# A change to a kernel

A Trainium2 kernel in raw Bass. Each change is traced through the code before it is run; then its result is given, and at the end why.

## The inputs

From the reference program:

~~~python
kernel_name = 'mk_adj_preln_d4_adj_128_d39bb3'
~~~

The reference program's inputs, by name, type and shape:

~~~text
x: float32 [8192, 128]
adj: float32 [8192, 8192]
L0_gnn_t: float32 [1]
L0_gnn_alpha: float32 [1]
L0_gnn_W: float32 [128, 128]
L0_gnn_b: float32 [128]
L1_gnn_W: float32 [128, 128]
L2_gnn_W: float32 [128, 128]
L2_gnn_b: float32 [128]
L3_gnn_W: float32 [128, 128]
L3_gnn_b: float32 [128]
~~~

## The kernel

This version passes the check below. Parts that the changes do not touch are left out, as marked.

~~~python
import concourse.bass as bass
from concourse import mybir
from contextlib import ExitStack
P = 128
TPG = 4
GROUP = TPG * P
PIECE = 512
SLOTS = 4
TOPK = 32
PREFIX = 64
NEAR = 4
# ... lines 12 to 17 stand in the diff
BURST = 2
NAT = 4
CT = 4
SGG = 2
LN_EPS = 1e-5
fp32 = mybir.dt.float32
u32 = mybir.dt.uint32
u16 = mybir.dt.uint16
u8 = mybir.dt.uint8
# ... lines 27 to 30 left out
AX = mybir.AxisListType
# ... lines 32 to 34 left out
class Steps:
    def __init__(self, engine, semaphore, carrier):
        self.engine, self.semaphore, self.carrier = engine, semaphore, carrier
        self.base, self.turn, self.per, self.k = 0, None, 0, 0
    def value(self, k):
        return self.base + k if self.turn is None else self.turn * self.per + (self.base + k)
    def mark(self, instruction):
        instruction.then_inc(self.semaphore, 1)
        self.k += 1
        return self.k
    def settle(self, k=None, tell=None):
        self.engine.wait_ge(self.semaphore, self.value(self.k if k is None else k))
        if tell is not None:
            self.engine.sem_inc(tell, 1)
        elif self.turn is not None:
            self.engine.sem_inc(self.carrier, 1)
    def link(self, instruction, tell=None):
        self.mark(instruction)
        self.settle(tell=tell)
    def enter(self, turn, per):
        self.base, self.turn, self.per, self.k = self.base + self.k, turn, per, 0
    def leave(self, turns):
        assert self.k == self.per, (self.k, self.per)
        self.base, self.turn, self.k = self.base + turns * self.per, None, 0
def build(nc, x, adj, alpha, w0, b0, w1, w2, b2, w3, b3, out):
    N = x.shape[0]
    NT = N // P
    NG = NT // TPG
    NPC = N // PIECE
    BPP = PIECE // P
    NP = NT // 2
    K4 = NPC // SLOTS
    NSG = NG // SGG
    TSG = TPG * SGG
    SGW = GROUP * SGG
    CHUNKS = NT // CT
# ... lines 71 to 77 stand in the diff
    EARLY = 6
    PARTS = [(0, 3), (3, 6), (6, 8)]
    DONE = [(0, 16), (16, 32), (32, 48), (48, 56), (56, 64)]
    PAIRS = NG * NP
    NPIECES = NG * NPC
    NKEY = 3
# ... lines 84 to 91 left out
    HEAD = PREFIX + 1
    table = nc.dram_tensor("h_table", (HEAD + N, P), fp32).ap()
# ... lines 94 to 99 left out
    with ctx:
        def sb(name, shape, dt=fp32):
            return ctx.enter_context(nc.sbuf_tensor(name, shape, dt))
# ... lines 103 to 106 left out
        X = sb("X", [P, NT, P])
        HB = sb("HB", [P, NT, ROW])
        H = HB[:, :, 0:P]
        GR = sb("GR", [P, NT, ROW])
        G = GR[:, :, 0:P]
        AGG = H
        D = sb("D", [P, 9 * 1024])
        PIECES = sb("PIECES", [P, max(SLOTS * TPG * PIECE, N)])
        ATS = sb("ATS", [P, NAT, 2 * GROUP])
        AT = [ATS[:, i, :] for i in range(NAT)]
        HT = sb("HT", [P, 2, GROUP])
# ... lines 118 to 123 left out
        W = [sb(f"W{i}", [P, P]) for i in range(4)]
        bias = sb("bias", [P, 3, P])
        alph = sb("alph", [P, 2])
        IDXN = sb("IDXN", [P, NT, 1 + NEAR_OWN], u16)
# ... lines 128 to 134 stand in the diff
            aside[0] += n
            assert aside[0] <= PIECE
            return iota[:, aside[0] - n:aside[0]]
        keep = [later(TPG * FAR_POOL).rearrange("p (r k) -> p r k", r=TPG) for _ in range(2)]
        over = later(6 * FAR_POOL).rearrange("p (a k) -> p a k", a=6)
        fidx_row = later(TOPK)
        OWNM = sb("OWNM", [P, NT])
# ... lines 142 to 151 left out
        s4 = sb("s4", [P, 14, TPG])
        f8 = sb("f8", [P, 8])
        fidx = sb("fidx", [P, TOPK], u32)
        pfxn = sb("pfxn", [HEAD, P])
        nothing = sb("nothing", [P, FAR_OWN])
        no_key = sb("no_key", [P, FAR_POOL])
# ... lines 158 to 164 stand in the diff
                  for i in range(SLOTS)]
        slot_v = [PIECES[:, i * 2 * SGW:(i + 1) * 2 * SGW].rearrange("p (h y) -> p h y", h=SGG)
                  for i in range(SLOTS)]
        def block_of(i, b, r):
            at = i * 2 * SGW + (r // TPG) * 2 * GROUP + b * GROUP + (r % TPG) * P
            return PIECES[:, at:at + P]
        SQ = D[:, 0:N].rearrange("p (t f) -> p t f", f=P)
# ... lines 172 to 190 stand in the diff
        flat = ATS[:, :, :].rearrange("p i x -> p (i x)")
        GB = flat.rearrange("p (g r f) -> p g r f", r=TPG, f=P)
        Hc = [flat[:, i * CT * ROW:(i + 1) * CT * ROW].rearrange("p (t f) -> p t f", f=ROW) for i in range(2)]
        far_pools = [far_pool, flat[:, 2 * CT * ROW:2 * CT * ROW + FAR_POOL * P].rearrange("p (k f) -> p k f", f=P)]
        KEPT = 2 * GROUP // P
        far_kept = HT[:, :, :].rearrange("p b x -> p (b x)").rearrange("p (k f) -> p k f", f=P)
        gmax, pmax = agg4[:, 0, :], agg4[:, 1, :]
# ... lines 198 to 200 left out
        at = [0]
# ... lines 202 to 213 left out
        top = part(TPG * 16).rearrange("p (r k) -> p r k", r=TPG)
# ... lines 215 to 219 left out
        KEY = [part(TPG * PIECE).rearrange("p (r x) -> p r x", r=TPG) for _ in range(NKEY)]
# ... lines 221 to 242 left out
        def acc(i, r):
            return banks[i][r // 3][:, (r % 3) * ROW:(r % 3 + 1) * ROW]
        def acc_rows(i, n):
            count = SPANS[n][1] - SPANS[n][0]
# ... lines 247 to 266 left out
        carrier = {e: sem(f"carrier_{e}") for e in ("dve", "act", "pe", "sp", "pool")}
# ... lines 268 to 292 left out
        piece_multiplied = sem("piece_multiplied")
# ... lines 294 to 306 left out
        head_stored = sem("head_stored")
        table_stored = [sem(f"table_stored{s}") for s in range(NSG)]
# ... lines 309 to 313 left out
        early_own_gathered = sem("early_own_gathered")
        early_pool_gathered = sem("early_pool_gathered")
        late_gathered = sem("late_gathered")
        pool_kept = sem("pool_kept")
        pool_reduced = sem("pool_reduced")
        merged = sem("merged")
        rested = sem("rested")
# ... lines 321 to 327 left out
        tiles_made = sem("tiles_made")
        sums_added = sem("sums_added")
# ... lines 330 to 344 left out
        FULL_N = 16 * (OWN_N + NEAR_POOL)
# ... lines 346 to 355 left out
        def _(sp):
            for c, rows in enumerate(ROWS_IN):
                sp.dma_start(X[:, rows, :], x_v[:, rows, :]).then_inc(x_loaded[c], 16)
            def general_rows():
                sp.wait_ge(ctl_ready, 1)
                any_general = sp.value_load(CTL[0:1, 3, 0:1], min_val=0, max_val=1)
                with sp.If(any_general > 0):
                    with sp.Fori(0, NT) as t:
                        general = sp.value_load(CTL[0:1, 2, bass.ds(t, 1)], min_val=0, max_val=1)
                        sp.wait_ge(row_used, t + 1)
                        sp.sem_inc(carrier["sp"], 1)
                        with sp.If(general > 0):
                            sp.dma_start(D[:, 0:N], adj_rows[bass.ds(t, 1), :, :]).then_inc(row_loaded, 16)
                        with sp.Else():
                            sp.dma_start(D[0:16, 0:8], adj_rows[0, 0:16, 0:8]).then_inc(row_loaded, 16)
# ... lines 371 to 374 left out
            for n in range(NPIECES):
                if n >= SLOTS:
# ... lines 377 to 379 left out
                    if (n - SLOTS) % NPC == 0:
                        sp.wait_ge(heads_seen, (n - SLOTS) // NPC + 1)
                sp.dma_start(pieces[n % SLOTS], adj_v[n // NPC, n % NPC, :, :, :]).then_inc(piece_loaded[n % SLOTS], 16)
            def load_wide(q, s, k):
                sp.wait_ge(piece_multiplied, q + 1)
                sp.dma_start(slot_v[q % SLOTS], turned_v[s, k, :, :, :]).then_inc(piece_loaded[q % SLOTS], 16)
            for i in range(NAT):
                sp.wait_ge(pair_stored[i], STORED // NSG)
# ... lines 388 to 393 left out
            for s in range(NSG):
                for i in range(NAT):
                    sp.wait_ge(pair_stored[i], STORED * (s + 1) // NSG)
# ... lines 397 to 405 left out
            for k, (first, end) in enumerate(DONE):
                sp.wait_ge(x_done, k + 1)
                sp.dma_start(out_v[:, first:end, :], X[:, first:end, :]).then_inc(s_out, 16)
            sp.wait_ge(s_out, 16 * len(DONE))
        @block.gpsimd
        def _(pool):
# ... lines 412 to 421 left out
            pool.memset(nothing[:, :], float(PREFIX)).then_inc(extra_constants, 1)
# ... lines 423 to 444 left out
            def gather(slot, rows, index, done, inc):
                pool.indirect_dma_start(slot, None, rows, bass.IndirectOffsetOnAxis(ap=index, axis=0)).then_inc(done, inc)
# ... lines 447 to 457 stand in the diff
                        rest(so_far, k)
                    gather(ring[:, k, :], rows, index[:, k:k + 1], done, 16)
            def pool_gathers(ring, rows, index, n, cuts, done, so_far, held):
                def leaf(count):
                    most = ring.shape[1]
                    for k in range(count):
                        if so_far is not NO_REST and (held + k) % BURST == 0:
                            rest(so_far, held + k)
                        share = most * (k + 1) // count - most * k // count
                        gather(ring[:, k, :], rows, index[:, k:k + 1], done, 16 * share)
                    if so_far is not NO_REST and rests(held + count, held + most):
                        pool.sem_inc(rested, rests(held + count, held + most))
                if len(cuts) == 1:
                    leaf(cuts[0])
                    return
                with pool.If(n < cuts[0] + 1):
                    leaf(cuts[0])
                with pool.Else():
                    pool_gathers(ring, rows, index, n, cuts[1:], done, so_far, held)
            def near_gathers(q, n, staged, so_far):
                par = q % 2
                pool.wait_ge(idx_staged, staged)
                pool.sem_inc(carrier["pool"], 1)
# ... lines 481 to 483 left out
            def far_gathers(g, n, staged, free, so_far):
                par = g % 2
                pool.wait_ge(idx_staged, staged)
                pool.sem_inc(carrier["pool"], 1)
                own_gathers(far_own[par], table, idx_own[par], far_own_gathered[par], so_far)
                pool.wait_ge(far_pool_free, free)
                pool.sem_inc(carrier["pool"], 1)
                pool_gathers(far_pools[par], table, idx_pool[par], n, FAR_CUTS, far_pool_gathered[par],
                             so_far, OWN_F)
            pool.wait_ge(ctl_ready, 1)
# ... lines 494 to 500 stand in the diff
                    near_gathers(k, n, i * 2 + (k + 1), i * (2 * RESTS_N) + k * RESTS_N)
            n = pool.value_load(CTL[0:1, 0, NG - 1:NG], min_val=1, max_val=NEAR_POOL)
            near_gathers(NG - 2, n, NG - 1, (NG - 2) * RESTS_N)
            NEAR_RESTS = (NG - 1) * RESTS_N
            for s in range(SGG, LATE):
                pool.wait_ge(table_stored[s], 16)
            n = pool.value_load(CTL[0:1, 1, 0:1], min_val=1, max_val=FAR_POOL)
            pool.wait_ge(idx_staged, NG)
# ... lines 509 to 515 stand in the diff
            with pool.If(any_general > 0):
                with pool.Fori(0, NT) as t:
                    pool.wait_ge(extra_staged, t + 1)
                    pool.sem_inc(carrier["pool"], 1)
                    for k in range(TOPK):
                        gather(extra[:, k, :], table, idx_extra[:, k:k + 1], extra_gathered[k % 2], 16)
                    for i in range(2):
                        pool.wait_ge(extra_gathered[i], t * (8 * TOPK) + 8 * TOPK)
                        pool.sem_inc(carrier["pool"], 1)
                pool.wait_ge(extra_reduced, NT)
# ... lines 526 to 539 stand in the diff
            pe.wait_ge(ident_ready, 4)
            nc.tensor.transpose(psX[:, 0:P], wnat[:, 0, :], ident[:, :])
            nc.tensor.transpose(psX[:, P:2 * P], wnat[:, 1, :], ident[:, :]).then_inc(weights_transposed, 1)
            def turn_h0(u):
                for c, (first, _) in enumerate(PARTS_IN):
# ... lines 545 to 548 left out
                for r in range(TPG):
                    last = nc.tensor.transpose(psT[u % 2][:, r * P:(r + 1) * P], H[:, u * TPG + r, :], ident[:, :])
                last.then_inc(h0_turned, 1)
            def project_h0(u):
# ... lines 553 to 555 left out
                for r in range(TPG):
                    last = nc.tensor.matmul((psX, psY)[u % 2][:, r * P:(r + 1) * P], HT[:, u % 2, r * P:(r + 1) * P],
                                            W[0][:, :], start=True, stop=True)
                last.then_inc(h0_out, 1)
# ... lines 560 to 568 left out
            def turn_pair(K):
# ... lines 570 to 574 left out
                for b in range(2):
                    x0 = h * 2 * P + b * P
                    for r in range(TPG):
                        last = nc.tensor.transpose(psT[h][:, b * GROUP + r * P:b * GROUP + (r + 1) * P],
                                                   pieces[n % SLOTS][:, r, x0:x0 + P], ident[:, :])
                    last.then_inc(pair_transposed, 1)
            def add_pair(K):
# ... lines 582 to 584 left out
                for b in range(2):
                    j = 2 * k + b
                    pe.wait_ge(pair_copied, 2 * K + b + 1)
                    for r in range(TPG):
                        last = nc.tensor.matmul(sum4(r), AT[K % NAT][:, b * GROUP + r * P:b * GROUP + (r + 1) * P],
                                                HB[:, j, :], start=(j == 0 and r % 2 == 0),
                                                stop=(j == NT - 1 and r % 2 == 1))
                last.then_inc(pair_used, 1)
            def turn_h1(u, b):
# ... lines 594 to 598 left out
                for r in range(TPG):
                    last = nc.tensor.transpose(psX[:, r * P:(r + 1) * P], G[:, u * TPG + r, :], ident[:, :])
                last.then_inc(pj_turned, 1)
            def project_h1(u, b):
# ... lines 603 to 605 left out
                for r in range(TPG):
                    last = nc.tensor.matmul((psX if b < len(PREPS) - 1 else psY)[:, r * P:(r + 1) * P], HT[:, u % 2, r * P:(r + 1) * P], W[1][:, :],
                                            start=True, stop=True)
                last.then_inc(pj_out, 1)
# ... lines 610 to 624 left out
            def turn_h2(u):
                pe.wait_ge(h2_ready, u + 1)
                pe.wait_ge(pj_copied, UNITS + u)
                for r in range(TPG):
                    last = nc.tensor.transpose(psX[:, r * P:(r + 1) * P], AGG[:, u * TPG + r, :], ident[:, :])
                last.then_inc(pj_turned, 1)
            def project_h2(u):
# ... lines 632 to 635 left out
                for r in range(TPG):
                    last = nc.tensor.matmul(psY[:, r * P:(r + 1) * P], HT[:, u % 2, r * P:(r + 1) * P], W[2][:, :],
                                            start=True, stop=True)
                last.then_inc(pj_out, 1)
            def turn_prefix():
                pe.wait_ge(pj_taken, UNITS + 1)
                pe.wait_ge(pj_copied, UNITS + SGG)
                nc.tensor.transpose(psX[:, 0:PREFIX], AGG[0:PREFIX, 0, :], ident[0:PREFIX, 0:PREFIX])\
                    .then_inc(prefix_t, 1)
            def turn_prefix_back():
                pe.wait_ge(pj_taken, UNITS + SGG)
                pe.wait_ge(prefix_scanned, 1)
                nc.tensor.transpose(psY[0:PREFIX, P:2 * P], pfx[:, 1, :], ident[:, :]).then_inc(prefix_n, 1)
            def turned_pass():
                pe.wait_ge(pair_copied, 2 * PAIRS)
                pe.wait_ge(agg_copied, NG)
                for s in range(NSG):
                    for k in range(NP):
# ... lines 654 to 661 left out
                        for b in range(2):
                            j = 2 * k + b
                            for r in range(TSG):
                                last = nc.tensor.matmul(acc(s % 2, r), block_of(q % SLOTS, b, r),
                                                        GR[:, j, :], start=(j == 0 and opens(r)),
                                                        stop=(j == NT - 1 and closes(r)))
                        last.then_inc(piece_multiplied, 1)
# ... lines 669 to 686 left out
                for u in range(2 * (NSG - 1), 2 * NSG):
                    turn_h2(u)
                    project_h2(u)
            def span_half(i, j, par, h, kk):
                slot = 2 * h + kk
                pe.wait_ge(piece_loaded[slot], i * (16 * NSG) + j * 16 + (par * 8 * NSG + loaded(PIECES_L1)))
# ... lines 693 to 701 stand in the diff
                with pe.Fori(0, NSG // 2) as j:
# ... lines 703 to 714 stand in the diff
                    into = psX[:, :]
                    pe.wait_ge(pj_copied, 2 * UNITS + u)
                else:
                    into = psT[u % 2][:, 0:GROUP]
                    pe.wait_ge(pj_copied, 2 * UNITS + u - 1)
                    pe.wait_ge(sums_added, CHUNKS * NSG + 2)
                for r in range(TPG):
                    last = nc.tensor.transpose(into[:, r * P:(r + 1) * P], AGG[:, u * TPG + r, :], ident[:, :])
                last.then_inc(pj_turned, 1)
            def project_out(u):
                pe.wait_ge(pj_copied, 2 * UNITS + u + 1)
                into = psY[:, :] if u < EARLY else halves[u % 2]
# ... lines 727 to 730 left out
                for r in range(TPG):
                    last = nc.tensor.matmul(into[:, r * P:(r + 1) * P], HT[:, u % 2, r * P:(r + 1) * P], W[3][:, :],
                                            start=True, stop=True)
                last.then_inc(pj_out, 1)
            def last_chunk():
                i, par = CHUNKS // 2 - 1, 1
                pe.wait_ge(tiles_made, CHUNKS * CT)
# ... lines 738 to 744 stand in the diff
                        if turn >= 0:
                            turn_out(turn)
                project_out(EARLY - 1)
# ... lines 748 to 752 left out
            pe.sem_inc(piece_multiplied, SLOTS)
            pe.sem_inc(sums_added, 2)
# ... lines 755 to 760 left out
        def _(act):
# ... lines 762 to 808 left out
            def copy_sums(g):
# ... lines 810 to 812 left out
                for h in range(2):
                    t = g * TPG + 2 * h
                    nc.scalar.activation(RS[:, t:t + 2], sum4_rows(h)[:, :, P], ACT.Copy)
                    last = nc.scalar.activation(agg4[:, 2 * h:2 * h + 2, :], sum4_rows(h)[:, :, 0:P], ACT.Copy,
                                                scale=alph[:, 0:1])
                last.then_inc(agg_copied, 1)
# ... lines 819 to 882 left out
            def take_sums(s):
# ... lines 884 to 889 left out
                for n, (first, end) in enumerate(SPANS):
                    ts = slice(s * TSG + first, s * TSG + end)
                    nc.scalar.activation(DEN[:, ts], acc_rows(s % 2, n)[:, :, P], ACT.Copy)
                    last = nc.scalar.activation(AGG[:, ts, :], acc_rows(s % 2, n)[:, :, 0:P], ACT.Copy)
# ... lines 894 to 1054 left out
        def _(dve):
# ... lines 1056 to 1061 left out
            def tell_act(n=1):
                asked[0] += n
                dve.sem_inc(for_act, n)
# ... lines 1065 to 1120 left out
            def see_head(g):
# ... lines 1122 to 1124 left out
                pk.mark(v.tensor_reduce(small_of(g)[:, least_of(g), :], pieces[n % SLOTS][:, :, 0:PREFIX], AX.X,
                                        ALU.min))
                pk.settle(tell=heads_seen)
            def pick(g):
                found = cand[g % 2]
# ... lines 1130 to 1137 stand in the diff
                for r in range(TPG):
                    pk.mark(v.tensor_tensor_scan(zcum[:, r, :], ones, zero[g % 2][:, r, :], 0.0, ALU.mult, ALU.add))
                pk.mark(v.tensor_scalar(sp[:, 5, :], sp[:, least_of(g), :], 0.0, None, ALU.is_lt))
                pk.settle()
                yield
                pk.mark(v.tensor_tensor(kf.rearrange("p (k e) -> p k e", e=8), cf.rearrange("p (k e) -> p k e", e=8),
                                        base.unsqueeze(2).to_broadcast([P, TPG * NPC, 8]), ALU.add))
# ... lines 1145 to 1185 left out
                pk.mark(v.tensor_copy(POOLN[:, g, :], pooln[:, 0:NEAR_POOL]))
                pk.mark(v.tensor_copy(POOLF[:, g, :], poolf[:, 0:FAR_POOL]))
                pk.mark(v.tensor_reduce(s4[:, 9, :], pos[:, near, :, :].rearrange("p c r e -> p r c e"), AX.XY, ALU.add))
                pk.mark(v.tensor_reduce(sp[:, 8, :], pos[:, far, :, :].rearrange("p c r e -> p r c e"), AX.XY, ALU.add))
                pk.settle()
# ... lines 1191 to 1197 stand in the diff
                yield
                pk.mark(v.tensor_reduce(sp[:, 3, :], zcum, AX.X, ALU.add))
                pk.mark(v.scalar_tensor_tensor(s4[:, 4, :], sp[:, 1, :], float(TOPK) - 0.5, s4[:, 4, :], ALU.is_gt, ALU.max))
                pk.mark(v.tensor_reduce(FLAGS[:, 0, g:g + 1], sp[:, 10, :], AX.X, ALU.add))
                pk.mark(v.tensor_reduce(FLAGS[:, 1, g:g + 1], sp[:, 11, :], AX.X, ALU.add))
                pk.mark(v.tensor_tensor(sp[:, 7, :], s4[:, 7, :], sp[:, 8, :], ALU.subtract))
# ... lines 1204 to 1215 left out
                pk.mark(v.scalar_tensor_tensor(sp[:, 9, 0:1], FLAGS[:, 0, g:g + 1], NEAR_POOL + 0.5, sp[:, 9, 0:1],
                                               ALU.is_gt, ALU.max))
                pk.mark(v.scalar_tensor_tensor(topd, top, 0.0, topd, ALU.is_gt, ALU.mult))
                pk.settle()
# ... lines 1220 to 1226 stand in the diff
            def update(g):
                ts = slice(g * TPG, (g + 1) * TPG)
                yield from pause(2)
# ... lines 1230 to 1314 left out
            def adjacency_pass():
                picks, sums, prep = iter(()), iter(()), iter(())
                see_head(0)
                for n in range(NPIECES):
# ... lines 1319 to 1330 left out
                    for h in range(2):
                        dve.wait_ge(keyed, n * TPG + (h + 1) * KROWS)
                        for r in range(h * KROWS, (h + 1) * KROWS):
                            last = v.max(cand[g % 2][:, c, r, :], KEY[n % NKEY][:, r, :])
                        last.then_inc(scanned, 1)
# ... lines 1336 to 1353 left out
            def general_form():
                STEPS = 3 * ROUNDS_ALL + 7
                any_general = dve.value_load(CTL[0:1, 3, 0:1], min_val=0, max_val=1)
                with dve.If(any_general > 0):
                    ge = Steps(dve, general_step, carrier["dve"])
                    with dve.Fori(0, NG) as g:
                        ge.enter(g, STEPS * TPG)
                        for r in range(TPG):
# ... lines 1362 to 1364 left out
                            dve.sem_inc(carrier["dve"], 1)
# ... lines 1366 to 1381 left out
                            with dve.Else():
                                dve.sem_inc(general_step, STEPS)
                                dve.sem_inc(row_used, 1)
            def stage_list(q):
                if q >= 2 * NG:
                    return
                g, par = (q + 1 if q < NG - 1 else 0 if q <= NG else q - NG), q % 2
                near_list = q < NG - 1 or q == NG
                ts = slice(g * TPG, (g + 1) * TPG)
                count = NEAR_POOL if near_list else FAR_POOL
# ... lines 1392 to 1398 stand in the diff
                mark(v.tensor_scalar(empty, key, 0.0, None, ALU.is_equal))
                settle()
                mark(v.tensor_tensor(keep[par][:, 0, 0:count], o1, empty, ALU.add))
                link(v.scalar_tensor_tensor(key, empty, lane[:, 0:1], key, ALU.mult, ALU.add))
                link(v.scalar_tensor_tensor(at_row, o1, -float(STRIDE), key, ALU.mult, ALU.add))
                link(v.scalar_tensor_tensor(at_row, o2, -float(STRIDE), at_row, ALU.mult, ALU.add))
                link(v.scalar_tensor_tensor(at_row, o3, -float(STRIDE), at_row, ALU.mult, ALU.add))
                mark(v.tensor_scalar(idx_pool[par][:, 0:count], at_row, float(PREFIX), None, ALU.add))
                mark(v.tensor_scalar(keep[par][:, 0, 0:count], keep[par][:, 0, 0:count], NOT_HERE, None, ALU.mult))
                mark(v.tensor_scalar(keep[par][:, 3, 0:count], o3, -NOT_HERE, NOT_HERE, ALU.mult, ALU.add))
                link(v.tensor_tensor(o1, o1, o2, ALU.subtract))
                link(v.tensor_tensor(o2, o2, o3, ALU.subtract))
                mark(v.tensor_scalar(keep[par][:, 1, 0:count], o1, -NOT_HERE, NOT_HERE, ALU.mult, ALU.add))
                mark(v.tensor_scalar(keep[par][:, 2, 0:count], o2, -NOT_HERE, NOT_HERE, ALU.mult, ALU.add))
                settle(tell=idx_staged)
            def pool_max(out, ring, kept, mask, n, cuts, done, kept_before):
                def leaf(count):
                    if done:
                        dve.wait_ge(pool_reduced, done)
                    v.tensor_tensor(kept[:, 0:count, :], ring[:, 0:count, :],
                                    mask[:, 0:count].unsqueeze(2).to_broadcast([P, count, P]), ALU.add).then_inc(pool_kept, 1)
                    dve.wait_ge(pool_kept, kept_before + 1)
                    v.tensor_reduce(out, kept[:, 0:count, :].rearrange("p k f -> p f k"), AX.X, ALU.max)\
                        .then_inc(pool_reduced, 1)
# ... lines 1423 to 1429 left out
            def near_group(q):
# ... lines 1431 to 1433 left out
                dve.wait_ge(near_gathered[par], FULL_N * (q // 2 + 1))
# ... lines 1435 to 1437 left out
                dve.sem_inc(carrier["dve"], 1)
                for r in range(TPG):
                    own = near_own[par][:, r * (1 + NEAR_OWN):(r + 1) * (1 + NEAR_OWN), :]
                    mark(v.tensor_reduce(base[:, r, :], own.rearrange("p k f -> p f k"), AX.X, ALU.max))
                for r in range(TPG):
                    pool_max(agg4[:, r, :], near_pool[par], near_kept, keep[par][:, r, :], n, NEAR_CUTS, q * TPG + r,
                             q * TPG + r)
                dve.wait_ge(pool_reduced, (q + 1) * TPG)
                settle()
                link(v.tensor_tensor(base, base, agg4[:, :, :], ALU.max))
                stage_list(q + 2)
# ... lines 1449 to 1482 stand in the diff
                dve.wait_ge(pool_reduced, done + 1)
                dve.sem_inc(carrier["dve"], 1)
                link(v.tensor_tensor(gmax, pmax, AGG[:, r, :], ALU.max))
                v.tensor_tensor(X[:, r, :], X[:, r, :], gmax, ALU.add).then_inc(x_ready, 1)
            def merge_base(g):
                dve.wait_ge(table_stored[g // SGG], 16)
                for r in range(TPG):
                    t = g * TPG + r
                    mark(v.scalar_tensor_tensor(AGG[:, t, :], AGG[:, t, :], OWNM[:, t:t + 1], GB[:, g % GBG, r, :],
                                                ALU.add, ALU.max))
                settle()
            def merge_extra():
                any_general = dve.value_load(CTL[0:1, 3, 0:1], min_val=0, max_val=1)
                with dve.If(any_general > 0):
                    with dve.Fori(0, NT) as t:
                        v.tensor_copy(idx_extra[:, :].unsqueeze(1), IDXG[:, bass.ds(t, 1), :]).then_inc(extra_staged, 1)
                        for i in range(2):
                            dve.wait_ge(extra_gathered[i], t * (8 * TOPK) + 8 * TOPK)
                            dve.sem_inc(carrier["dve"], 1)
# ... lines 1502 to 1504 left out
                        dve.sem_inc(carrier["dve"], 1)
# ... lines 1506 to 1508 left out
                        dve.sem_inc(extra_reduced, 1)
            def far_own_rows(t, count):
                g, par = t // TPG, t // TPG % 2
                if t % TPG == 0:
                    dve.wait_ge(far_own_gathered[par], 16 * OWN_F * ((g + 1) // 2))
                    dve.sem_inc(carrier["dve"], 1)
                for u in range(t, t + count):
                    r = u % TPG
                    own = far_own[par][:, r * FAR_OWN:(r + 1) * FAR_OWN, :]
# ... lines 1518 to 1521 left out
            TURNS = 2 * (-(-FAR_POOL // KEPT))
            def parts_max(t, n, cuts, ring, kept, mask, out, kept_before, reduced_before):
                def leaf(count):
                    turns = -(-count // KEPT)
                    step = reduced_before
                    for k in range(turns):
                        first, end = count * k // turns, count * (k + 1) // turns
                        size = end - first
                        dve.wait_ge(pool_reduced, step)
                        v.tensor_tensor(kept[:, 0:size, :], ring[:, first:end, :],
                                        mask[:, first:end].unsqueeze(2).to_broadcast([P, size, P]), ALU.add)\
                            .then_inc(pool_kept, 1)
                        dve.wait_ge(pool_kept, kept_before + k + 1)
                        v.tensor_reduce(part_max[k], kept[:, 0:size, :].rearrange("p k f -> p f k"), AX.X, ALU.max)\
                            .then_inc(pool_reduced, 1)
                        step += 1
                    for k in range(1, turns):
                        dve.wait_ge(pool_reduced, step)
                        v.tensor_tensor(gmax, gmax, part_max[k], ALU.max).then_inc(pool_reduced, 1)
                        step += 1
                    dve.wait_ge(pool_reduced, step)
                    v.tensor_tensor(out, gmax, AGG[:, t, :], ALU.max).then_inc(pool_reduced, 1)
                    step += 1
                    if turns < TURNS // 2:
                        dve.sem_inc(pool_kept, TURNS // 2 - turns)
                        dve.sem_inc(pool_reduced, reduced_before + TURNS - step)
                if len(cuts) == 1:
                    leaf(cuts[0])
                    return
                with dve.If(n < cuts[0] + 1):
                    leaf(cuts[0])
                with dve.Else():
                    parts_max(t, n, cuts[1:], ring, kept, mask, out, kept_before, reduced_before)
            def far_tile(t):
# ... lines 1556 to 1559 left out
                if r == 0:
                    dve.wait_ge(far_pool_gathered[par], 16 * FAR_POOL * ((g + 1) // 2))
                dve.sem_inc(carrier["dve"], 1)
                parts_max(t, n, FAR_CUTS, far_pools[par], far_kept, keep[par][:, r, :], gmax,
                          NT + t * (TURNS // 2), NT + t * TURNS)
                dve.wait_ge(pool_reduced, NT + (t + 1) * TURNS)
                dve.sem_inc(carrier["dve"], 1)
                v.tensor_tensor(X[:, t, :], X[:, t, :], gmax, ALU.add).then_inc(x_ready, 1)
                if r == TPG - 1:
                    dve.sem_inc(far_pool_free, 1)
# ... lines 1570 to 1573 left out
            def l1_rows(s):
# ... lines 1575 to 1652 left out
                for u in range(2 * first, 2 * end):
                    dve.wait_ge(pj_out, UNITS + u + 1)
                    v.tensor_tensor(AGG[:, u * TPG:(u + 1) * TPG, :], psY[:, :].rearrange("p (r f) -> p r f", f=P),
                                    group_bias(1), ALU.add).then_inc(pj_taken, 1)
                if first == 0:
                    dve.wait_ge(prefix_copied, 1)
# ... lines 1659 to 1664 stand in the diff
                    for at, _ in enumerate(l1_rows(s), 1):
# ... lines 1666 to 1679 stand in the diff
                dve.wait_ge(piece_multiplied, SLOTS + PIECES_L1 + 2 * (m + 1))
                if c:
                    dve.wait_ge(sums_added, m - NSG + 3)
                for n, (first, end) in enumerate(SPANS):
                    sums = GR[:, s * TSG + first:s * TSG + end, :]
                    if c == 0:
                        last = v.tensor_copy(sums, acc_rows(m % 2, n))
                    else:
                        last = v.tensor_tensor(sums, acc_rows(m % 2, n), sums, ALU.add)
                last.then_inc(sums_added, 1)
            def add_own(c):
                dve.wait_ge(tiles_made, (c + 1) * CT)
                dve.wait_ge(sums_added, c * NSG + 3)
# ... lines 1693 to 1696 left out
            dve.sem_inc(row_used, 1)
# ... lines 1698 to 1714 left out
            dve.sem_inc(pass_ready, 1)
# ... lines 1716 to 1724 left out
            dve.sem_inc(flags_ready, 1)
# ... lines 1726 to 1906 left out
~~~

## The check

Each version is built for the chip and then run in the instruction-level simulator with its race detector on. The run must end, and the outputs must be finite and agree with the reference within bounds. A version can fail by a data race, a semaphore race, a deadlock, NaN or inf, wrong values, a read of memory that it has not written, or a refusal by the build. The simulator fills memory that was never written with NaN and refuses most reads of bytes that still belong to an earlier tile. The race detector takes semaphore waits and drains, with what follows from them, as order. Queue order serves between TensorE's matmuls and transposes, except in the row-tile case below; on another engine it does not order a compute instruction's write after an earlier compute instruction's read, whatever the distance. It also counts as data races, when nothing orders them, two engines on one PSUM bank and 32-partition quadrant, reads included; two matmuls from different row tiles of one tiling mode into one bank and quadrant; and two Pool instructions in which different Q7 cores both read or both write the same 16 partitions, the cores being counted from each operand's start partition. A wait on an engine's compute instruction covers its earlier compute instructions. Most reads of SBUF or PSUM bytes last written under another tensor's name are refused, padding included.

## Change 1, to the kernel above

~~~diff
--- before.py
+++ after.py
@@ -12,6 +12,7 @@
 ROUNDS_ALL = TOPK // 8
 NEAR_OWN, NEAR_POOL = 3, 12
 FAR_OWN, FAR_POOL = 6, 22
+LATE_OWN = 2
 NEAR_CUTS = [5, 6, 8, NEAR_POOL]
 FAR_CUTS = [12, 14, 17, FAR_POOL]
 STRIDE = 8320
@@ -71,7 +72,8 @@
     ROW = P + 1
     SPANS = [(0, 3), (3, 6), (6, 8)]
     NEAR_BY = {(2 + k, at): [3 * k + n] for k in range(5) for n, at in enumerate((5, 12, "end"))}
-    LATE = 6
+    LATE = 7
+    LATE_PIECES = (NSG - LATE) * SGW // PIECE
     PREPS = [(0, 3), (3, 6), (6, 9), (9, 12), (12, 16)]
     UNIT_GAP = 12
     BEHIND = 4
@@ -128,7 +130,7 @@
         IDXF = sb("IDXF", [P, NT, FAR_OWN], u16)
         POOLN = sb("POOLN", [P, NG, NEAR_POOL], u16)
         POOLF = sb("POOLF", [P, NG, FAR_POOL], u16)
-        idx_own = [sb(f"idx_own{i}", [P, TPG * FAR_OWN], u32) for i in range(2)]
+        idx_own = [sb(f"idx_own{i}", [P, TPG * (1 + FAR_OWN)], u32) for i in range(2)]
         idx_pool = [sb(f"idx_pool{i}", [P, FAR_POOL], u32) for i in range(2)]
         aside = [0]
         def later(n):
@@ -158,7 +160,6 @@
         IDXG = sb("IDXG", [P, NT, TOPK], u16)
         idx_extra = sb("idx_extra", [P, TOPK], u32)
         tsc = sb("tsc", [P, 2, 6])
-        idle_end = sb("idle_end", [P, 384], u8)
         lane = sb("lane", [P, 1])
         eps_col = sb("eps_col", [P, 1])
         pieces = [PIECES[:, i * TPG * PIECE:(i + 1) * TPG * PIECE].rearrange("p (r x) -> p r x", r=TPG)
@@ -172,19 +173,21 @@
         def slots(first, count):
             return D[:, first * P:(first + count) * P].rearrange("p (k f) -> p k f", f=P)
         OWN_N, OWN_F = TPG * (1 + NEAR_OWN), TPG * FAR_OWN
-        early_own, early_pool = slots(28, OWN_F), slots(6, FAR_POOL)
+        OWN_E, OWN_L = TPG * (1 + FAR_OWN), TPG * LATE_OWN
+        early_own, early_pool = slots(28, OWN_E), slots(6, FAR_POOL)
         early_kept = slots(56, NEAR_POOL)
         late_rows = GR[:, :, :].rearrange("p t f -> p (t f)")
         def late_slots(first, count):
             return late_rows[:, first * P:(first + count) * P].rearrange("p (k f) -> p k f", f=P)
-        late_own, late_pool = late_slots(0, OWN_N), late_slots(OWN_N, NEAR_POOL)
-        late_kept = late_slots(OWN_N + NEAR_POOL, NEAR_POOL)
+        late_own, late_pool = late_slots(0, OWN_L), late_slots(OWN_L, NEAR_POOL)
+        late_kept = late_slots(OWN_L + NEAR_POOL, NEAR_POOL)
         near_own = [slots(i * (OWN_N + NEAR_POOL), OWN_N) for i in range(2)]
         near_pool = [slots(i * (OWN_N + NEAR_POOL) + OWN_N, NEAR_POOL) for i in range(2)]
         near_kept = slots(2 * (OWN_N + NEAR_POOL), NEAR_POOL)
         far_own = [slots(i * (OWN_F + FAR_POOL), OWN_F) for i in range(2)]
         far_pool = slots(OWN_F, FAR_POOL)
         extra = slots(0, TOPK)
+        idle = D[:, 70 * P:70 * P + 96].bitcast(u8)
         pfx = D[:, 71 * P:72 * P].rearrange("p (k f) -> p k f", f=PREFIX)
         FLAGR = D[:, N:N + 3 * NG].rearrange("p (a t) -> p a t", t=NG)
         ctlf = D[0:1, N + 3 * NG:N + 7 * NG].rearrange("p (a t) -> p a t", t=NG)
@@ -447,11 +450,12 @@
             def rests(first, last):
                 return len([k for k in range(first, last) if k % BURST == 0])
             RESTS_N, RESTS_F = rests(0, OWN_N + NEAR_POOL), rests(0, OWN_F + FAR_POOL)
+            RESTS_E = rests(0, OWN_E + FAR_POOL)
             NO_REST = None
             def rest(so_far, held):
                 pool.wait_ge(rested, so_far + (rests(0, held) + 1))
                 pool.sem_inc(carrier["pool"], 1)
-                pool.memset(idle_end[:, :], 0).then_inc(rested, 1)
+                pool.memset(idle, 0).then_inc(rested, 1)
             def own_gathers(ring, rows, index, done, so_far):
                 for k in range(ring.shape[1]):
                     if so_far is not NO_REST and k % BURST == 0:
@@ -494,7 +498,7 @@
             for s in range(SGG):
                 pool.wait_ge(table_stored[s], 16)
             pool.wait_ge(head_stored, 16)
-            pool.memset(idle_end[:, :], 0).then_inc(rested, 1)
+            pool.memset(idle, 0).then_inc(rested, 1)
             with pool.Fori(0, (NG - 2) // 2) as i:
                 for k in range(2):
                     n = pool.value_load(CTL[0:1, 0, bass.ds(i * 2 + (k + 1), 1)], min_val=1, max_val=NEAR_POOL)
@@ -509,7 +513,8 @@
             own_gathers(early_own, early_table, idx_own[1], early_own_gathered, NEAR_RESTS)
             pool.wait_ge(far_pool_free, 1)
             pool_gathers(early_pool, early_table, idx_pool[1], n, FAR_CUTS, early_pool_gathered,
-                         NEAR_RESTS, OWN_F)
+                         NEAR_RESTS, OWN_E)
+            EARLY_RESTS = NEAR_RESTS + RESTS_E
             for s in range(LATE, NSG):
                 pool.wait_ge(table_stored[s], 16)
             any_general = pool.value_load(CTL[0:1, 3, 0:1], min_val=0, max_val=1)
@@ -526,14 +531,14 @@
             n = pool.value_load(CTL[0:1, 0, 0:1], min_val=1, max_val=NEAR_POOL)
             pool.wait_ge(idx_staged, NG + 1)
             own_gathers(late_own, table, idx_own[0], late_gathered, NO_REST)
-            pool_gathers(late_pool, table, idx_pool[0], n, NEAR_CUTS, late_gathered, NO_REST, OWN_N)
+            pool_gathers(late_pool, table, idx_pool[0], n, NEAR_CUTS, late_gathered, NO_REST, OWN_L)
             with pool.Fori(0, (NG - 2) // 2) as i:
                 for k in range(2):
                     n = pool.value_load(CTL[0:1, 1, bass.ds(i * 2 + (k + 1), 1)], min_val=1, max_val=FAR_POOL)
                     far_gathers(k + 1, n, i * 2 + (NG + k + 2), i * 2 + (k + 2),
-                                i * (2 * RESTS_F) + ((k + 1) * RESTS_F + NEAR_RESTS))
+                                i * (2 * RESTS_F) + (k * RESTS_F + EARLY_RESTS))
             n = pool.value_load(CTL[0:1, 1, NG - 1:NG], min_val=1, max_val=FAR_POOL)
-            far_gathers(NG - 1, n, 2 * NG, NG, (NG - 1) * RESTS_F + NEAR_RESTS)
+            far_gathers(NG - 1, n, 2 * NG, NG, (NG - 2) * RESTS_F + EARLY_RESTS)
         @block.tensor
         def _(pe):
             pe.wait_ge(s_load, LOADS)
@@ -693,9 +698,9 @@
                 for b in range(2):
                     jj = 2 * kk + b
                     for r in range(TSG):
-                        last = nc.tensor.matmul(acc(h, r), block_of(slot, b, r), Hc[par][:, jj, :],
+                        last = nc.tensor.matmul(acc(h, r), block_of(slot, b, r), Hc[par % 2][:, jj, :],
                                                 start=(jj == 0 and opens(r)), stop=(jj == CT - 1 and closes(r)))
-                last.then_inc(piece_multiplied, 1)
+                return last
             def chunk_spans(i, par):
                 pe.wait_ge(tiles_made, i * (2 * CT) + (par + 1) * CT)
                 pe.sem_inc(carrier["pe"], 1)
@@ -703,12 +708,25 @@
                     for h in range(2):
                         pe.wait_ge(sums_added, i * (2 * NSG) + j * 2 + (par * NSG + h + 1))
                         for kk in range(2):
-                            span_half(i, j, par, h, kk)
+                            span_half(i, j, par, h, kk).then_inc(piece_multiplied, 1)
             def chunk_products():
+                first_chunk()
                 with pe.Fori(0, CHUNKS // 2 - 1) as i:
-                    for par in range(2):
+                    for par in range(1, 3):
                         chunk_spans(i, par)
-                chunk_spans(CHUNKS // 2 - 1, 0)
+            def first_chunk():
+                pe.wait_ge(tiles_made, CT // 2)
+                pe.wait_ge(sums_added, 1)
+                span_half(0, 0, 0, 0, 0).then_inc(piece_multiplied, 1)
+                pe.wait_ge(sums_added, 2)
+                span_half(0, 0, 0, 1, 0)
+                pe.wait_ge(tiles_made, CT)
+                span_half(0, 0, 0, 0, 1).then_inc(piece_multiplied, 2)
+                span_half(0, 0, 0, 1, 1).then_inc(piece_multiplied, 1)
+                for s in range(2, NSG):
+                    pe.wait_ge(sums_added, s + 1)
+                    for kk in range(2):
+                        span_half(0, s // 2, 0, s % 2, kk).then_inc(piece_multiplied, 1)
             def turn_out(u):
                 pe.wait_ge(out_scaled, u // SGG + 1)
                 if u < EARLY:
@@ -738,7 +756,7 @@
                 for s in range(NSG):
                     pe.wait_ge(sums_added, (CHUNKS - 1) * NSG + s + 1)
                     for kk in range(2):
-                        span_half(i, s // 2, par, s % 2, kk)
+                        span_half(i, s // 2, par, s % 2, kk).then_inc(piece_multiplied, 1)
                         turn = 2 * s + kk - 10
                         if turn >= 1:
                             project_out(turn - 1)
@@ -1130,8 +1148,12 @@
                 sp = small_of(g)
                 cf, pf, kf = [a.rearrange("p c r e -> p (c r e)") for a in (found, pos, keys)]
                 base = basep if g < NG - 1 else cbase
-                near, far = (slice(0, NEAR), slice(NEAR, NPC)) if g else (slice(NPC - NEAR, NPC), slice(0, NPC - NEAR))
-                parts = ((near, 0, NEAR_OWN), (far, 8, FAR_OWN))
+                split = NEAR if g else NPC - LATE_PIECES
+                near, far = slice(0, split), slice(split, NPC)
+                if g == 0:
+                    near, far = far, near
+                near_own_count = NEAR_OWN if g else LATE_OWN
+                parts = ((near, 0, near_own_count), (far, 8, FAR_OWN))
                 kn = keys[:, near, :, :].rearrange("p c r e -> p (c r e)")
                 kfar = keys[:, far, :, :].rearrange("p c r e -> p (c r e)")
                 ts = slice(g * TPG, (g + 1) * TPG)
@@ -1191,7 +1213,7 @@
                 yield
                 pk.mark(v.tensor_tensor(zcum, zcum, sp[:, 2, :].unsqueeze(2).to_broadcast([P, TPG, PREFIX]), ALU.is_lt))
                 pk.mark(v.tensor_scalar(s4[:, 4, :], sp[:, 0, :], 0.0, None, ALU.is_gt))
-                pk.mark(v.tensor_scalar(sp[:, 10, :], s4[:, 9, :], -float(NEAR_OWN), 0.0, ALU.add, ALU.max))
+                pk.mark(v.tensor_scalar(sp[:, 10, :], s4[:, 9, :], -float(near_own_count), 0.0, ALU.add, ALU.max))
                 pk.mark(v.tensor_scalar(sp[:, 11, :], sp[:, 8, :], -float(FAR_OWN), 0.0, ALU.add, ALU.max))
                 pk.mark(v.tensor_tensor(s4[:, 7, :], sp[:, 1, :], s4[:, 9, :], ALU.subtract))
                 pk.settle()
@@ -1220,7 +1242,7 @@
                 yield
                 pk.mark(v.scalar_tensor_tensor(FLAGS[:, 2, g:g + 1], FLAGS[:, 1, g:g + 1], FAR_POOL + 0.5, sp[:, 9, 0:1],
                                                ALU.is_gt, ALU.max))
-                for into, (_, to, count) in zip((IDXN[:, ts, 1:], IDXF[:, ts, :]), parts):
+                for into, (_, to, count) in zip((IDXN[:, ts, 1:1 + near_own_count], IDXF[:, ts, :]), parts):
                     pk.mark(v.tensor_tensor(into, topd[:, :, to:to + count],
                                             sp[:, 3, :].unsqueeze(2).to_broadcast([P, TPG, count]), ALU.add))
                 pk.settle()
@@ -1392,7 +1414,15 @@
                 own, pooled = (IDXN[:, ts, :], POOLN[:, g, :]) if near_list else (IDXF[:, ts, :], POOLF[:, g, :])
                 held = OWN_N if near_list else OWN_F
                 key, o1, o2, o3, at_row, empty = [over[:, k, 0:count] for k in range(6)]
-                mark(v.tensor_copy(idx_own[par][:, 0:held], own.rearrange("p t k -> p (t k)")))
+                if q == NG - 1:
+                    early = idx_own[par][:, 0:OWN_E].rearrange("p (t k) -> p t k", t=TPG)
+                    mark(v.tensor_copy(early[:, :, 0:1], IDXN[:, ts, 0:1]))
+                    mark(v.tensor_copy(early[:, :, 1:], own))
+                elif q == NG:
+                    mark(v.tensor_copy(idx_own[par][:, 0:OWN_L].rearrange("p (t k) -> p t k", t=TPG),
+                                       own[:, :, 1:1 + LATE_OWN]))
+                else:
+                    mark(v.tensor_copy(idx_own[par][:, 0:held], own.rearrange("p t k -> p (t k)")))
                 link(v.tensor_copy(key, pooled))
                 for k, o in enumerate((o1, o2, o3)):
                     mark(v.tensor_scalar(o, key, float((k + 1) * STRIDE), None, ALU.is_gt))
@@ -1449,34 +1479,33 @@
                 if q == NG - 2:
                     dve.sem_inc(far_pool_free, 1)
             NEARS = (NG - 1) * TPG
-            def early_group():
+            def early_own_row(r):
+                if r == 0:
+                    dve.wait_ge(table_stored[0], 16)
+                    dve.wait_ge(head_stored, 16)
+                    dve.wait_ge(early_own_gathered, 16 * OWN_E)
+                    dve.sem_inc(carrier["dve"], 1)
+                own = early_own[:, r * (1 + FAR_OWN):(r + 1) * (1 + FAR_OWN), :]
+                link(v.tensor_reduce(gmax, own.rearrange("p k f -> p f k"), AX.X, ALU.max))
+                link(v.scalar_tensor_tensor(AGG[:, r, :], AGG[:, r, :], OWNM[:, r:r + 1], gmax, ALU.add, ALU.max))
+            def early_pool_row(r):
+                if r == 0:
+                    dve.wait_ge(early_pool_gathered, 16 * FAR_POOL)
+                    dve.sem_inc(carrier["dve"], 1)
                 n = dve.value_load(CTL[0:1, 1, 0:1], min_val=1, max_val=FAR_POOL)
-                dve.wait_ge(table_stored[0], 16)
-                dve.wait_ge(head_stored, 16)
-                dve.wait_ge(early_own_gathered, 16 * OWN_F)
+                parts_max(r, n, FAR_CUTS, early_pool, early_kept, keep[1][:, r, :], AGG[:, r, :],
+                          NEARS + r * (TURNS // 2), NEARS + r * TURNS)
+                dve.wait_ge(pool_reduced, NEARS + (r + 1) * TURNS)
                 dve.sem_inc(carrier["dve"], 1)
-                for r in range(TPG):
-                    own = early_own[:, r * FAR_OWN:(r + 1) * FAR_OWN, :]
-                    link(v.tensor_reduce(gmax, own.rearrange("p k f -> p f k"), AX.X, ALU.max))
-                    link(v.scalar_tensor_tensor(AGG[:, r, :], AGG[:, r, :], OWNM[:, r:r + 1], gmax, ALU.add, ALU.max))
-                dve.wait_ge(early_pool_gathered, 16 * FAR_POOL)
-                dve.sem_inc(carrier["dve"], 1)
-                for r in range(TPG):
-                    parts_max(r, n, FAR_CUTS, early_pool, early_kept, keep[1][:, r, :], AGG[:, r, :],
-                              NEARS + r * (TURNS // 2), NEARS + r * TURNS)
-                    dve.wait_ge(pool_reduced, NEARS + (r + 1) * TURNS)
-                    dve.sem_inc(carrier["dve"], 1)
-                stage_list(NG + 1)
             def late_tile(r):
                 n = dve.value_load(CTL[0:1, 0, 0:1], min_val=1, max_val=NEAR_POOL)
                 if r:
                     dve.wait_ge(x_ready, r)
                 else:
-                    dve.wait_ge(late_gathered, FULL_N)
+                    dve.wait_ge(late_gathered, 16 * (OWN_L + NEAR_POOL))
                 dve.sem_inc(carrier["dve"], 1)
-                own = late_own[:, r * (1 + NEAR_OWN):(r + 1) * (1 + NEAR_OWN), :]
-                link(v.tensor_reduce(gmax, own.rearrange("p k f -> p f k"), AX.X, ALU.max))
-                link(v.tensor_tensor(AGG[:, r, :], AGG[:, r, :], gmax, ALU.max))
+                for k in range(LATE_OWN):
+                    link(v.tensor_tensor(AGG[:, r, :], AGG[:, r, :], late_own[:, r * LATE_OWN + k, :], ALU.max))
                 done = NEARS + TPG * TURNS + r
                 pool_max(pmax, late_pool, late_kept, keep[0][:, r, :], n, NEAR_CUTS, done,
                          NEARS + TPG * (TURNS // 2) + r)
@@ -1659,6 +1688,17 @@
                     link(v.tensor_tensor_scan(pfx[:, 1, :], pfx[:, 0, :], pfx[:, 0, :], FAR_BELOW, ALU.max, ALU.max),
                          tell=prefix_scanned)
                 answered()
+            def beside_last_rows(at):
+                if at == 7:
+                    for r in range(3):
+                        early_own_row(r)
+                if at == 8:
+                    early_own_row(3)
+                if at == 11:
+                    for g in range(SGG * (LATE - 1), SGG * LATE):
+                        merge_base(g)
+                if at == 12:
+                    early_pool_row(0)
             def turned_pass():
                 near_done, merged_to = 1, 1
                 for s in range(NSG):
@@ -1666,14 +1706,21 @@
                         for q in NEAR_BY.get((s, at), []):
                             near_group(q)
                             near_done = q + 2
+                        if s == NSG - 1:
+                            beside_last_rows(at)
                     for q in NEAR_BY.get((s, "end"), []):
                         near_group(q)
                         near_done = q + 2
-                    if s == NSG - 1:
-                        early_group()
-                    while merged_to < near_done and (merged_to // SGG < s or s == NSG - 1):
+                    while merged_to < near_done and merged_to // SGG < min(s, LATE - 1):
                         merge_base(merged_to)
                         merged_to += 1
+                assert merged_to == SGG * (LATE - 1) and near_done == NG
+                early_pool_row(1)
+                for g in range(SGG * LATE, NG):
+                    merge_base(g)
+                for r in range(2, TPG):
+                    early_pool_row(r)
+                stage_list(NG + 1)
                 dve.sem_inc(far_pool_free, 2)
             def add_sums(c, s):
                 m = c * NSG + s
~~~

### Trace

1. Hunks in order.
 - `LATE_OWN = 2`, `LATE` 6→7, `LATE_PIECES`.
 - `idx_own` widened; `idle_end` dropped; `idle` is a view of D.
 - `OWN_E`, `OWN_L`; early and late rings in D and GR.
 - Pool: `RESTS_E`, `EARLY_RESTS`, new `held` values.
 - PE: `span_half` returns its matmul; `first_chunk` peels chunk 0; the loop takes par 1 and 2.
 - `pick`: split and own counts for g = 0. `stage_list`: q = 15 and 16.
 - DVE: early work split into rows, `late_tile` reshaped, `beside_last_rows`, new merge order.

2. Sizes. `DONE` ends at 64 tiles, so N = 8192, NT = 64, NG = 16, NPC = 16, NSG = 8, SGW = 1024, CHUNKS = 16. `LATE_PIECES` = 1·1024/512 = 2. Group 0 has far pieces 0..13 and near pieces 14..15, which is exactly supergroup 7. That matches gathering early after `table_stored[6]` and late after `table_stored[7]`. Other groups keep slices 0..3 and 4..15.

3. Does `idle` touch live bytes? D has 9216 columns. `idle` covers 8960..9055, viewed as 384 bytes. `far_own[1]` is slots 46..69, ending at column 8959. `near_kept` and `early_kept` end at slot 67, `pfx` starts at 9088, and `ctlf` ends at 8303. These printed views are disjoint from `idle`. The first memset follows `table_stored` and `head_stored`, after the adjacency scratch. Later memsets wait on `rested`, and every Q7 core writes its own partitions. Nothing reads the view.

4. Does the wider `early_own` overlap something live? `OWN_E` = 4·7 = 28, giving slots 28..55, the bytes of `near_own[1]` and `near_pool[1]`. Their last user is q = 13, whose `near_group` then calls `stage_list(15)`; Pool waits `idx_staged` ≥ 16. `near_group(14)` uses slots 0..27, and the early pool (6..27) waits `far_pool_free` ≥ 1, raised after q = 14. The kept ring is 56..67. Closed.

5. Indices. At q = 15, par = 1, `early` is [P,4,7]: column 0 from `IDXN[:, ts, 0:1]`, columns 1..6 from IDXF, 28 words in all. The following `link` settles them before the notice. At q = 16, eight words come from IDXN columns 1..2. `pick` no longer writes column 3 of group 0, and the printed reads of that group no longer take it. The prefix entry needs the head, which Pool has waited for. The definition of `early_table` is left out; far lists use the same index base in both tables.

6. Rest counts. RESTS_N = 14, so NEAR_RESTS = 210. RESTS_E = rests(0,50) = 25: 14 for own rows and 11 for the pool, whichever leaf runs, since `rests(held + count, held + most)` fills the remainder. EARLY_RESTS = 235. Far g = 1 starts at 235, g = 2 at 258, and g = 15 at 235 + 14·23 = 557. Fourteen groups precede the last. The counts agree.

7. Late ring: own 8, pool 12, kept 12, GR columns 0..4095, smaller than before. Increments total 16·8 + 16·12 = 320, and the wait is 16·(8+12) = 320. Slice `r * LATE_OWN + k` follows the index order. Each maximum is linked. Pool's wait on `table_stored[7]` puts the writes after the PE readings of GR that produced the last table rows.

8. `first_chunk`, piece by piece. Slot = 2h + kk. Multiplications use slots 0, 2, 1, 3. After the first, base+1 frees slot 0. After slots 2 and 1, +2 gives base+3, with slots 0, 1, 2 all consumed. Then base+4. `add_sums` m = 0 wants base+2, reached at base+3 with both halves of h = 0 done; m = 1 wants base+4. The Trainium skill says matmuls complete in program order, so the uncounted span is covered.

9. Is the increment of 2 on a matmul legal? The Trainium skill lists compute semaphores as incrementing by 1. No printed compute instruction increments by 2, so a refusal by the build is a real residual risk, though that list does not describe a builder check.

10. Loop after it: i = 0, par = 1 gives `tiles_made` 8, `sums_added` 9 for s = 0, piece offset 64, Hc[1]. At i = 0, par = 2: 12, 17, 128, Hc[0]. At i = 6, par = 2: chunk 14, `tiles_made` 60. Chunk 15 is `last_chunk`. All 16 are covered.

11. The early `tiles_made` wait of 2: jj = 0 and 1 use the first two tiles, and jj = 2 and 3 wait for 4. The producer's lines are left out; totals of CT per chunk match one increment per tile. Accumulator banks: ACT's final `take_sums` precedes the rows from which tile 0 is eventually made. The start flags still fire at jj = 0 in separate bank sets.

12. Merge order. The last q = 14 at (6,"end") gives near_done = 16. The bound min(s,6) stops at merged_to = 12 after s = 6, and at s = 7 nothing moves, so the assertion 12 = 2·6 holds. Groups 12, 13 merge at at = 11, and 14, 15 in the tail. GB holds 8 groups; 12..15 occupy 4..7 and nothing overwrites them before `far_pool_free` rises by 2.

13. Can DVE block inside s = 7? It waits at at = 7 for gathers needing `table_stored[6]`. By shape, (2,5) waits for gathers needing `table_stored[1]`, the preceding supergroup, at an earlier step. So steps of s = 7 past 5 are not needed for table 6. Yield counts are left out, but at = 12 exists for s = 2..6. Rows 0 to 3 then use `pool_reduced` 60, 66, 72, 78, ending at 84, which `late_tile` expects; `pool_kept` goes 60, 63, 66, 69, ending at 72.

14. Sharing of gmax: `near_group` already overwrites all of agg4 between yields of `l1_rows`. Own rows link, and pool rows settle through `pool_reduced`. AGG rows 0..3 are written after table 0 and the head have been stored. `stage_list(17)` overwrites `keep[1]` and `idx_own[1]` only after all four rows; `far_own[1]` gathers wait for its notice at 18.

15. `pick`: near has 2·8 candidates per row, enough for a top eight. `near_own_count` reaches the excess count and the IDXN slice. The pool construction is left out; `parts` carries the counts.

16. Forecast: a pass. The riskiest new access is the peeled chunk with its uncounted span, closed by the +2 after slots 0, 2, 1. What remains is the legality of that increment and hidden uses of the far width.

Verdict before the run: it passes the check (chance of passing: 75 in 100).

### Result

The version passed the check. It also gave the right result on a Trainium2 chip.

## Why change 1 passed

A near version was refused by the build:

~~~text
AssertionError: ran out of SBUF while allocating tensor lane (dt.float32[128, 1]); need 4B, have 0B (base=229344, top=229344)
  line 1951, in kernel: build(nc, *args, out)
  line 164, in build: lane = sb("lane", [P, 1])
  line 104, in sb: return ctx.enter_context(nc.sbuf_tensor(name, shape, dt))
~~~

From that version to this one:

~~~diff
--- before.py
+++ after.py
@@ -161,5 +161,4 @@
         idx_extra = sb("idx_extra", [P, TOPK], u32)
         tsc = sb("tsc", [P, 2, 6])
-        idle_end = sb("idle_end", [P, 384], u8)
         lane = sb("lane", [P, 1])
         eps_col = sb("eps_col", [P, 1])
@@ -189,4 +188,5 @@
         far_pool = slots(OWN_F, FAR_POOL)
         extra = slots(0, TOPK)
+        idle = D[:, 70 * P:70 * P + 96].bitcast(u8)
         pfx = D[:, 71 * P:72 * P].rearrange("p (k f) -> p k f", f=PREFIX)
         FLAGR = D[:, N:N + 3 * NG].rearrange("p (a t) -> p a t", t=NG)
@@ -456,5 +456,5 @@
                 pool.wait_ge(rested, so_far + (rests(0, held) + 1))
                 pool.sem_inc(carrier["pool"], 1)
-                pool.memset(idle_end[:, :], 0).then_inc(rested, 1)
+                pool.memset(idle, 0).then_inc(rested, 1)
             def own_gathers(ring, rows, index, done, so_far):
                 for k in range(ring.shape[1]):
@@ -499,5 +499,5 @@
                 pool.wait_ge(table_stored[s], 16)
             pool.wait_ge(head_stored, 16)
-            pool.memset(idle_end[:, :], 0).then_inc(rested, 1)
+            pool.memset(idle, 0).then_inc(rested, 1)
             with pool.Fori(0, (NG - 2) // 2) as i:
                 for k in range(2):
~~~

Space is where this change could most easily have broken. `idx_own` goes from `TPG * FAR_OWN` = 24 words to `TPG * (1 + FAR_OWN)` = 28, so 16 bytes more in each of two tensors, 32 bytes of data. The near version kept `idle_end`, and the build's message shows SBUF full when it reached `lane`: "need 4B, have 0B", with base and top both 229344. `lane` itself is not new; it is only the tensor that came after the space ran out.

Dropping `idle_end = sb("idle_end", [P, 384], u8)` gives back 384 bytes, more than the growth, so the new total lies below that of the passing kernel.

The replacement, `idle = D[:, 70 * P:70 * P + 96].bitcast(u8)`, allocates nothing. It must then be free of live data: it covers D columns 8960 to 9055, 96 words or 384 bytes. `far_own[1]` ends at 8959 and `pfx` starts at 9088. The memsets start after `table_stored` and `head_stored` and are chained by `rested`. The printed lines never read the view. Some users of D are left out; the clean run supports their being out of the way.

The capacity rule comes from the message; the code gives the growth and the saving.

The trace in hindsight. The forecast was right, with one real risk untested. Step 3 decided the aliasing part: the view sits between column 8959 and column 9088. No step weighed SBUF bytes: step 1 notes "`idx_own` widened; `idle_end` dropped" and leaves it there. 32 bytes up against 384 down would have closed the risk without the full total.

The rest counts 210, 235 and 557, the late total 320, and the `pool_reduced` values 60 to 84 all hold.

The result settles step 9's doubt: a matmul with `then_inc(piece_multiplied, 2)` builds and runs, in the simulator and on the chip. Steps 5, 11, 13 and 15 leaned on left-out lines: `early_table`, the producer of `tiles_made`, the yields of `l1_rows`, and the pool construction.

To carry over. When a change widens tensors in a kernel whose SBUF may be nearly full, set the bytes added against the bytes freed. Where a scratch tensor becomes a view of a shared buffer, check that its range and its first write miss all live data there.
